# A change to a kernel

A Trainium2 kernel in Tile for eight cores. Each change is traced through the code before it is run; then its result is given, and at the end why.

## The inputs

From the reference program:

~~~python
kernel_name = 'mk_recurrent_d2_jaxref_r8_8caf19'
~~~

The reference program's inputs, by name, type and shape, before any split over the cores:

~~~text
L0_attn_x: bfloat16 [16, 256, 128]
L0_attn_W_w: bfloat16 [384, 128]
L0_attn_W_b: bfloat16 [384]
L0_attn_proj_w: bfloat16 [128, 128]
L0_attn_proj_b: bfloat16 [128]
L0_attn_ln_g: bfloat16 [128]
L0_attn_ln_b: bfloat16 [128]
L0_attn_rpb: bfloat16 [511, 16]
L0_ffn_gate_W: bfloat16 [128, 8]
L0_ffn_gate_b: bfloat16 [8]
L0_ffn_W1: bfloat16 [8, 128, 512]
L0_ffn_b1: bfloat16 [8, 512]
L0_ffn_W2: bfloat16 [8, 512, 128]
L0_ffn_b2: bfloat16 [8, 128]
L1_attn_W_Q: bfloat16 [128, 128]
L1_attn_W_K: bfloat16 [128, 128]
L1_attn_W_V: bfloat16 [128, 128]
L1_ffn_Wr: bfloat16 [128, 8]
L1_ffn_rb: bfloat16 [8]
L1_ffn_W1: bfloat16 [8, 128, 256]
L1_ffn_W2: bfloat16 [8, 256, 128]
L1_ffn_W3: bfloat16 [8, 128, 256]
L1_ffn_Ws1: bfloat16 [128, 256]
L1_ffn_Ws2: bfloat16 [256, 128]
L1_ffn_Ws3: bfloat16 [128, 256]
~~~

## The kernel

This version passes the check below. Parts that the changes do not touch are left out, as marked.

~~~python
import numpy as np
import ml_dtypes
from contextlib import ExitStack
import concourse.bass as bass
import concourse.tile as tile
from concourse import mybir
F32 = mybir.dt.float32
F16 = mybir.dt.float16
BF = mybir.dt.bfloat16
AF = mybir.ActivationFunctionType
ALU = mybir.AluOpType
AX = mybir.AxisListType
PERM = np.arange(256).reshape(128, 2).T.reshape(256)
def input_shard_spec():
    return {"L0_attn_x": (("core_a", "core_b", "hbm"), None, None)}
def _constants():
    p = np.arange(128)
    ident = np.eye(128, dtype=np.float32)
    flip = np.eye(128, dtype=np.float32)[::-1].copy()
    upper = (p[:, None] <= p[None, :]).astype(np.float32)
    cb1 = np.concatenate([ident, flip, upper], axis=1).astype(ml_dtypes.bfloat16)
    n = PERM.astype(np.float64)
# ... lines 23 to 26 left out
    power = np.arange(256, dtype=np.float64) / 512.0
    scale = scale_vec[None, :] ** power[:, None]
    inv_freq = 1.0 / 10000.0 ** (np.arange(64, dtype=np.float64) / 64)
    sinus = np.arange(256, dtype=np.float64)[:, None] * inv_freq[None, :]
    rep = lambda a: np.repeat(a, 2, axis=-1).T[:, PERM]
    tabs = [np.cos(sinus) * scale, np.sin(sinus) * scale, np.cos(sinus) / scale, np.sin(sinus) / scale]
    tabs = np.concatenate([rep(a) for a in tabs], axis=1).astype(np.float16)
    iota = (np.arange(1024) + 1.0).astype(np.float16).reshape(1, 1024)
    masks = np.stack([((p % 32) // 8 == m) for m in range(4)], axis=1)
    prior = np.broadcast_to(np.arange(8, 0, -1), (128, 8))
    eoff = np.broadcast_to(128 * np.arange(8), (128, 8))
    scol = p[:, None] + 1 + 128 * np.arange(8)[None, :]
    ecol = np.broadcast_to(np.arange(8), (128, 8))
    heads = p[:, None] // 8 == np.arange(16)[None, :]
    cf = np.concatenate([masks, prior, eoff, scol, ecol, heads], axis=1).astype(np.float32)
    blk = (np.arange(1024)[None, :] // 128 == np.arange(8)[:, None]).astype(ml_dtypes.bfloat16)
    return cb1, decay, tabs, iota, cf, blk
def kernel(tc, ins, outs):
# ... lines 45 to 49 left out
    with ExitStack() as st:
        st.enter_context(nc.allow_non_contiguous_dma(reason="small parameter loads"))
        st.enter_context(nc.allow_low_precision(reason="bf16 activations"))
        wp = st.enter_context(tc.tile_pool(name="weights", bufs=1))
        sp = st.enter_context(tc.tile_pool(name="work", bufs=2))
        dp = st.enter_context(tc.tile_pool(name="dram", bufs=1, space=bass.MemoryType.DRAM))
        pbig = st.enter_context(tc.tile_pool(name="pbig", bufs=1, space=bass.MemoryType.PSUM))
        pps = st.enter_context(tc.tile_pool(name="pps", bufs=1, space=bass.MemoryType.PSUM))
        turn = {}
        def rt(shape, dt, name, tag, bufs=2):
            k = turn[tag] = turn.get(tag, -1) + 1
            return sp.tile(shape, dt, name=name, tag=f"{tag}_{k % bufs}", bufs=1)
        def big():
            k = turn["big"] = turn.get("big", -1) + 1
            return pbig.tile([128, 1024], F32, name="big", tag=f"big{k % 2}", bufs=1)
        free_banks = [0, 1, 2, 3]
        def ps(dt=F32, hold=False, shape=None):
            k = free_banks.pop(0)
            t = pps.tile(shape or [128, 512 if dt == F32 else 1024], dt, name="ps", tag=f"ps{k}", bufs=1)
            if not hold:
                free_banks.append(k)
                return t
            return t, k
        def give(k):
            free_banks.append(k)
        V, S, G, T = nc.vector, nc.scalar, nc.gpsimd, nc.tensor
# ... lines 76 to 79 left out
        xs = [wp.tile([128, 2, 128], BF, name=f"xs{b}") for b in range(2)]
        cb = wp.tile([128, 384], BF, name="cb")
        ident, flip, upper = cb[:, 0:128], cb[:, 128:256], cb[:, 256:384]
        ww = wp.tile([128, 3, 128], BF, name="ww")
        rp = wp.tile([128, 2, 16], BF, name="rp")
        cf = wp.tile([128, 52], F32, name="cf")
        hm, prior, eoff, scol = cf[:, 0:4], cf[:, 4:12], cf[:, 12:20], cf[:, 20:28]
        wb3 = wp.tile([128, 3], BF, name="wb3")
        gw = wp.tile([128, 8], BF, name="gw")
        iot = wp.tile([128, 1024], F16, name="iot")
        pw = wp.tile([128, 128], BF, name="pw")
        rowp = wp.tile([128, 128], BF, name="rowp")
        blk = wp.tile([128, 1024], BF, name="blk")
        b1 = wp.tile([128, 512], BF, name="b1")
        w1 = wp.tile([128, 8, 512], BF, name="w1")
        w2 = wp.tile([128, 8, 4, 128], BF, name="w2")
        b2 = wp.tile([128, 1024], BF, name="b2")
        wq = wp.tile([128, 128], BF, name="wq")
        wk = wp.tile([128, 128], BF, name="wk")
        wv = wp.tile([128, 128], BF, name="wv")
        wr = wp.tile([128, 8], BF, name="wr")
        tabs = wp.tile([128, 1024], F16, name="tabs")
        dec = wp.tile([128, 512], BF, name="dec")
        m1 = wp.tile([128, 9, 256], BF, name="m1")
        m3 = wp.tile([128, 9, 256], BF, name="m3")
        m2 = wp.tile([128, 9, 2, 128], BF, name="m2")
        EB = wp.tile([128, 16, 256], BF, name="EB")
        erd = dp.tile([16, 384], BF, name="erd")
        rtd = dp.tile([256, 4096], BF, name="rtd")
        ER = wp.tile([16, 384], BF, name="ER")
# ... lines 110 to 112 left out
        def bcast_load(q, name, src, n):
            t = wp.tile([128, n], BF, name=name)
            q(out=t[:], in_=src.rearrange("(o d) -> o d", o=1).broadcast_to([128, n]))
            return t
        MS = tc.manual_schedule
        ET = mybir.EngineType
        with MS(engines={ET.SP}):
# ... lines 120 to 123 left out
            ld(out=cf[:], in_=cf_d[:])
            gb = bcast_load(ld, "gb", ins["L0_ffn_gate_b"], 8)
        sld(out=cb[:], in_=cb_d[:])
        sld(out=wb3[:], in_=ins["L0_attn_W_b"].rearrange("(s p) -> p s", p=128))
# ... lines 128 to 133 left out
        ones = wp.tile([128, 128], BF, name="ones")
        V.memset(ones[:], 1.0)
        fl = wp.tile([128, 69], BF, name="fl")
        nhalf = wp.tile([128, 4], F32, name="nhalf")
# ... lines 138 to 151 left out
        def normalise(dsts, srcs, mv, rs):
            for i, (dst, src) in enumerate(zip(dsts, srcs)):
                V.tensor_scalar(out=dst, in0=src, scalar1=mv[:, i, 0:1], scalar2=rs[:, i : i + 1], op0=ALU.subtract, op1=ALU.mult)
        two = lambda t: [t[:, i, :] for i in range(2)]
        def evac(eng, dst, src):
            if eng == "v":
                V.tensor_copy(out=dst, in_=src)
            else:
                S.copy(out=dst, in_=src)
        def trans(dst, srcs, eng="v", perm=None):
            p = ps(BF)
            n = len(srcs)
            for i, s in enumerate(srcs):
                T.transpose(p[:, i * 128 : (i + 1) * 128], s, ident if perm is None else perm)
            evac(eng, dst, p[:, 0 : n * 128])
        def trans_nat(dst, srcs, eng, perm=None):
            p = ps(BF)
            for i, s in enumerate(srcs):
                T.transpose(p[:, i * 128 : (i + 1) * 128], s, ident if perm is None else perm)
            evac(eng, dst.rearrange("d (p i) -> d i p", i=2), p[:, 0:256].rearrange("d (i p) -> d i p", i=2))
        bc3 = lambda t, n: t.rearrange("p (o e) -> p o e", o=1).broadcast_to([128, n, 8])
        bl3 = lambda t, n: t.rearrange("p (i o) -> p i o", o=1).broadcast_to([128, n, 8])
        def first_max(lv, n, dst, tag):
            mx = rt([128, n], F32, name="mx", tag=tag + "mx")
            V.reduce_max(out=mx[:], in_=lv, axis=AX.X)
            eq = rt([128, n, 8], F32, name="eq", tag=tag + "eq")
            V.tensor_tensor(out=eq[:], in0=lv, in1=bl3(mx[:], n), op=ALU.is_equal)
            V.tensor_mul(out=eq[:], in0=eq[:], in1=bc3(prior, n))
            pm = rt([128, n], F32, name="pm", tag=tag + "pm")
            V.reduce_max(out=pm[:], in_=eq[:], axis=AX.X)
            V.tensor_tensor(out=dst, in0=eq[:], in1=bl3(pm[:], n), op=ALU.is_equal)
        start_order = MS(engines={ET.DVE, ET.Activation, ET.Pool, ET.PE})
        start_order.__enter__()
        isq = float(1.0 / np.sqrt(128.0))
        G.memset(ER[:, 0:128], 0.0)
        G.memset(fl[:, 68:69], 1.0)
        vs = [wp.tile([128, 2, 16, 9], BF, name=f"vs{b}") for b in range(2)]
        xT = [wp.tile([128, 256], BF, name=f"xT{b}") for b in range(2)]
        xn = [wp.tile([128, 2, 128], BF, name=f"xn{b}") for b in range(2)]
        xnT = [wp.tile([128, 256], BF, name=f"xnT{b}") for b in range(2)]
        xnR = [wp.tile([128, 256], BF, name=f"xnR{b}") for b in range(2)]
        qT = [wp.tile([128, 256], BF, name=f"qT{b}") for b in range(2)]
        km = [[wp.tile([128, 256], BF, name=f"km{m}_{b}") for m in range(4)] for b in range(2)]
        h0 = wp.tile([128, 4, 1024], BF, name="h0")
        scr = wp.tile([128, 1], F32, name="scr")
        S.activation(out=scr[:], in_=ones[:, 0:1], func=AF.Exp)
        zer = wp.tile([128, 512], BF, name="zer")
        V.memset(zer[:], 0.0)
        warm, warm_k = ps(hold=True)
        def fill(n):
            for _ in range(n):
                T.matmul(warm[:], lhsT=ones[:], rhs=zer[:], start=True, stop=True)
        def scores0(b, t):
            s_ps = big()
            if t < 4:
                jj, mm = t // 2, t % 2
                for b2 in range(2):
                    for a in range(2):
                        r = slice(32 * (2 * jj + a), 32 * (2 * jj + a) + 32)
                        o = a * 512 + b2 * 256
                        T.matmul(s_ps[:, o : o + 256], lhsT=km[b][2 * mm + b2][r, 128:256], rhs=qT[b][r, :], start=True, stop=True)
                eb = EBv[:, jj, :, mm]
                pat = dict(a=2, b=2)
            else:
                jj = t - 4
                for m in range(4):
                    for a in range(2):
                        r = slice(32 * (2 * jj + a), 32 * (2 * jj + a) + 32)
                        o = a * 512 + m * 128
                        T.matmul(s_ps[:, o : o + 128], lhsT=km[b][m][r, 0:128], rhs=qT[b][r, 128:256], start=True, stop=True)
                eb = EB[:, 8 * jj : 8 * jj + 8, 0:128].rearrange("p (a b) q -> p a b q", a=2)
                pat = dict(a=2, b=4)
            e = rt([128, 1024], BF, name="e", tag="e", bufs=12)
            S.activation(out=e[:], in_=s_ps[:], func=AF.Exp, scale=isq)
            ev = e[:].rearrange("p (a b q) -> p a b q", **pat)
            E0[b][t] = e
            EBT[b][t] = (ev, eb)
        POOL_T = ((0, 1), (0,))
        EBT = [{}, {}]
        E0 = [{}, {}]
        def mask0(b, t):
            ev, eb = EBT[b][t]
            (G if t in POOL_T[b] else V).tensor_mul(out=ev, in0=ev, in1=eb)
        def keys_queries(b, eng):
            p = ps()
            T.matmul(p[:, 0:256], lhsT=wT[:, 0:128], rhs=xnT[b][:], start=True, stop=True)
            T.matmul(p[:, 256:512], lhsT=wT[:, 128:256], rhs=xnR[b][:], start=True, stop=True)
            if eng == "s":
                S.activation(out=qT[b][:], in_=p[:, 0:256], func=AF.Identity, bias=wbf[:, 0:1])
            else:
                V.tensor_scalar_add(out=qT[b][:], in0=p[:, 0:256], scalar1=wbf[:, 0:1])
            kT = rt([128, 256], BF, name="kT", tag="kT")
            V.tensor_scalar_add(out=kT[:], in0=p[:, 256:512], scalar1=wbf[:, 1:2])
            for m in range(4):
                V.tensor_scalar_mul(out=km[b][m][:], in0=kT[:], scalar1=hm[:, m : m + 1])
        def values(b, eng):
            p = ps()
            for i in range(2):
                T.matmul(p[:, i * 128 : (i + 1) * 128], lhsT=xnR[b][:, i * 128 : (i + 1) * 128], rhs=wT[:, 256:384], start=True, stop=True)
            evac(eng, vs[b][:, :, :, 0:8], p[:, 0:256].rearrange("p (i h d) -> p i h d", i=2, h=16))
        fill(8)
        mv0, rs0 = [], []
        for b in range(2):
            mv, rs = stats(two(xs[b]), "s0")
            mv0.append(mv)
            rs0.append(rs)
        for b in range(2):
            G.memset(vs[b][:, :, :, 8:9], 1.0)
        for c in range(4):
            gld(out=b1[32 * c : 32 * c + 8, :], in_=ins["L0_ffn_b1"])
            gld(out=blk[32 * c : 32 * c + 8, :], in_=blk_d[:])
        wbf = wp.tile([128, 3], F32, name="wbf")
        normalise(two(xn[0]), two(xs[0]), mv0[0], rs0[0])
        V.tensor_copy(out=wbf[:], in_=wb3[:])
        wT = wp.tile([128, 384], BF, name="wT")
        trans(xT[0][:], two(xs[0]), "v")
        trans(wT[:], [ww[:, i, :] for i in range(3)], "s")
        trans_nat(xnT[0][:], two(xn[0]), "s")
        trans_nat(xnR[0][:], two(xn[0])[::-1], "s", flip)
        trans(xT[1][:], two(xs[1]), "v")
        normalise(two(xn[1]), two(xs[1]), mv0[1], rs0[1])
        gps = ps()
        T.matmul(gps[:, 0:8], lhsT=ones[:], rhs=gw[:], start=True, stop=True)
        gc = wp.tile([128, 8], F32, name="gc")
        gh = wp.tile([128, 2, 8], BF, name="gh")
        keys_queries(0, "s")
        rps, rps_k = ps(hold=True)
        T.matmul(rps[0:16, 128:256], lhsT=rp[:, 0, :], rhs=flip, start=True, stop=True)
        T.matmul(rps[0:16, 0:128], lhsT=rp[:, 1, :], rhs=flip, start=True, stop=True)
        fill(4)
        V.scalar_tensor_tensor(out=gc[:], in0=gps[:, 0:8], scalar=-1.0 / 128, in1=gw[:], op0=ALU.mult, op1=ALU.add)
        V.tensor_copy(out=gh[:, 0, :], in_=gc[:])
        V.tensor_sub(out=gh[:, 1, :], in0=gc[:], in1=gh[:, 0, :])
        lps, lps_k = ps(hold=True)
        for i in range(4):
            for k in range(2):
                T.matmul(lps[:, i * 8 : i * 8 + 8], lhsT=xT[i // 2][:, (i % 2) * 128 : (i % 2) * 128 + 128], rhs=gh[:, k, :], start=(k == 0), stop=(k == 1))
        rmx = wp.tile([16, 2], F32, name="rmx")
        V.reduce_max(out=rmx[:, 0:1], in_=rps[0:16, 0:256], axis=AX.X)
        ch = wp.tile([16, 1], F32, name="ch")
        lg = wp.tile([128, 4, 8], F32, name="lg")
        gl = lambda i: V.scalar_tensor_tensor(out=lg[:, i, :], in0=lps[:, i * 8 : i * 8 + 8], scalar=rs0[i // 2][:, i % 2 : i % 2 + 1], in1=gb[:], op0=ALU.mult, op1=ALU.add)
        gl(0)
        V.tensor_scalar(out=ch[:], in0=rmx[:, 0:1], scalar1=rps[0:16, 0:1], scalar2=-0.5, op0=ALU.add, op1=ALU.mult)
        for i in range(1, 4):
            gl(i)
        give(lps_k)
        scores0(0, 0)
        S.activation(out=ER[:, 128:384], in_=rps[0:16, 0:256], func=AF.Exp, bias=ch[:], scale=1.0)
        scores0(0, 1)
        fill(2)
        ecol = cf[:, 28:36]
        m8 = wp.tile([128, 4, 8], F32, name="m8r")
        i8 = wp.tile([128, 4, 8], mybir.dt.uint16, name="i8r")
        for i in range(4):
            V.max(out=m8[:, i, :], in_=lg[:, i, :])
        for i in range(4):
            V.max_index(out=i8[:, i, :], in_max=m8[:, i, :], in_values=lg[:, i, :])
        mk = wp.tile([128, 4, 8], BF, name="mk")
        V.tensor_tensor(out=mk[:], in0=bc3(ecol, 4), in1=i8[:, :, 0:1].broadcast_to([128, 4, 8]), op=ALU.is_equal)
        pe2 = wp.tile([128, 2, 4, 8], F32, name="pe2")
        V.tensor_mul(out=pe2[:, 1], in0=mk[:], in1=bc3(eoff, 4))
        cps = ps()
        for i in range(4):
            for i2 in range(i + 1):
                T.matmul(cps[:, i * 8 : i * 8 + 8], lhsT=(upper if i2 == i else ones[:]), rhs=mk[:, i2, :], start=(i2 == 0), stop=(i2 == i))
        V.tensor_reduce(out=rmx[:, 1:2], in_=rps[0:16, 0:256], axis=AX.X, op=ALU.min)
        give(rps_k)
        rg = wp.tile([16, 2], F32, name="rg")
        V.tensor_scalar_add(out=rg[:], in0=rmx[:], scalar1=ch[:])
        rg2 = wp.tile([16, 2], F32, name="rg2")
        V.tensor_scalar(out=rg2[:], in0=rg[:], scalar1=-80.0, scalar2=30.0, op0=ALU.max, op1=ALU.min)
        V.tensor_tensor(out=rg2[:], in0=rg2[:], in1=rg[:], op=ALU.is_equal)
        V.tensor_mul(out=fl[0:16, 68:69], in0=rg2[:, 0:1], in1=rg2[:, 1:2])
        scores0(0, 2)
        V.tensor_mul(out=pe2[:, 0], in0=cps[:, 0:32].rearrange("p (i e) -> p i e", i=4), in1=mk[:])
        po = wp.tile([128, 2, 4], F32, name="po")
        V.reduce_sum(out=po[:], in_=pe2[:], axis=AX.X)
        slot = wp.tile([128, 4], F32, name="slot")
        V.tensor_add(out=slot[:], in0=po[:, 0, :], in1=po[:, 1, :])
        fill(1)
        give(warm_k)
        trans_nat(xnT[1][:], two(xn[1]), "s")
        trans_nat(xnR[1][:], two(xn[1])[::-1], "s", flip)
        Pd = []
        for i in range(4):
            t = wp.tile([128, 1024], BF, name=f"Pd{i}")
            V.tensor_scalar(out=t[:], in0=iot[:], scalar1=slot[:, i : i + 1], scalar2=None, op0=ALU.is_equal)
            Pd.append(t)
        with MS(engines={ET.SP}):
            ld(out=erd[:], in_=ER[:])
            base = erd[:, 1:257]
            for hh in range(2):
                src = bass.AP(tensor=base.tensor, offset=base.offset + hh * 8 * 384, ap=[[1, 128], [384, 8], [1, 256]])
                ld(out=EB[:, hh * 8 : hh * 8 + 8, :], in_=src)
            for e in range(0, 8, 4):
                ld(out=w2[:, e : e + 4], in_=ins["L0_ffn_W2"][e : e + 4].rearrange("e (p c) d -> p e c d", c=4))
            ld(out=b2[:], in_=ins["L0_ffn_b2"].rearrange("e d -> (e d)").rearrange("(o f) -> o f", o=1).broadcast_to([128, 1024]))
            ld(out=rowp[:], in_=ins["L0_attn_proj_b"].rearrange("(o d) -> o d", o=1).broadcast_to([128, 128]))
            lng = bcast_load(ld, "lng", ins["L0_attn_ln_g"], 128)
            lnb = bcast_load(ld, "lnb", ins["L0_attn_ln_b"], 128)
            ld(out=wq[:], in_=ins["L1_attn_W_Q"])
            ld(out=wk[:], in_=ins["L1_attn_W_K"])
            ld(out=wv[:], in_=ins["L1_attn_W_V"])
            ld(out=wr[:], in_=ins["L1_ffn_Wr"])
            rb = bcast_load(ld, "rb", ins["L1_ffn_rb"], 8)
            ld(out=tabs[:], in_=tabs_d[:])
            ld(out=dec[:], in_=decay_d[:])
            ld(out=m3[:, 0:8, :], in_=ins["L1_ffn_W3"].rearrange("e d h -> d e h"))
            ld(out=m1[:, 0:8, :], in_=ins["L1_ffn_W1"].rearrange("e d h -> d e h"))
            ld(out=m2[:, 0:8], in_=ins["L1_ffn_W2"].rearrange("e (p c) d -> p e c d", c=2))
            ld(out=m3[:, 8, :], in_=ins["L1_ffn_Ws3"])
            ld(out=m1[:, 8, :], in_=ins["L1_ffn_Ws1"])
            ld(out=m2[:, 8], in_=ins["L1_ffn_Ws2"].rearrange("(p c) d -> p c d", c=2))
        xps_k = [ps(hold=True) for _ in range(2)]
        xps = [t for t, _ in xps_k]
        for i in range(4):
            for hf in range(2):
                T.matmul(xps[hf][:], lhsT=xn[i // 2][:, i % 2, :], rhs=Pd[i][:, hf * 512 : hf * 512 + 512], start=(i == 0), stop=(i == 3))
            if i == 1:
                scores0(0, 3)
                scores0(0, 4)
        xe = [wp.tile([128, 512], BF, name=f"xe{hf}") for hf in range(2)]
        evac("v", xe[0][:], xps[0][:])
        evac("v", xe[1][:], xps[1][:])
        for _, k in xps_k:
            give(k)
        scores0(0, 5)
        values(0, "v")
        pob = wp.tile([128, 2, 4], BF, name="pob")
        V.tensor_copy(out=pob[:], in_=po[:])
        V.tensor_scalar(out=fl[:, 64:68], in0=po[:, 0, :], scalar1=128.5, scalar2=None, op0=ALU.is_lt)
        w1v = w1[:].rearrange("p e (q c) -> p e c q", c=4)
        def experts_in(hf, c2):
            hs = slice(hf * 512, hf * 512 + 512)
            hp = big()
            for cc in range(2):
                c = 2 * c2 + cc
                r = slice(32 * c, 32 * c + 8)
                T.matmul(hp[:, cc * 512 : cc * 512 + 512], lhsT=b1[r, :].rearrange("e (q c) -> e c q", c=4)[:, c, :], rhs=blk[r, hs], start=True, stop=True, skip_group_check=True)
            for cc in range(2):
                for e4 in range(4):
                    e = hf * 4 + e4
                    o = cc * 512 + e4 * 128
                    T.matmul(hp[:, o : o + 128], lhsT=w1v[:, e, 2 * c2 + cc, :], rhs=xe[hf][:, e4 * 128 : e4 * 128 + 128], start=False, stop=True, skip_group_check=True)
            S.activation(out=h0[:, 2 * c2 : 2 * c2 + 2, hs], in_=hp[:].rearrange("p (c s) -> p c s", c=2), func=AF.Gelu)
        projT = wp.tile([128, 128], BF, name="projT")
        lng2 = wp.tile([128, 128], BF, name="lng2")
        lnb2 = wp.tile([128, 128], BF, name="lnb2")
        brow = wp.tile([128, 128], BF, name="brow")
        def proj_consts():
            trans(projT[:], [pw[:]], "v")
            yield
            G.tensor_scalar_mul(out=lng2[:], in0=lng[:], scalar1=0.5)
            G.tensor_scalar_mul(out=lnb2[:], in0=lnb[:], scalar1=0.5)
            bps = ps()
            T.matmul(bps[:, 0:128], lhsT=wb3[:, 2:3].broadcast_to([128, 128]), rhs=projT[:], start=True, stop=True)
            V.tensor_add(out=brow[:], in0=bps[:, 0:128], in1=rowp[:])
            yield
        bc = lambda t: t[:].rearrange("p (o d) -> p o d", o=1).broadcast_to([128, 2, 128])
        def project0(xn_, on, gates, dst):
            y, y_k = ps(hold=True)
# ... lines 414 to 428 left out
            for i in range(2):
                V.scalar_tensor_tensor(out=yc[:, i, :], in0=yv[:, i, :], scalar=mv[:, i, 0:1], in1=ga[:, i, :], op0=ALU.subtract, op1=ALU.mult)
            give(y_k)
            yield
            for i in range(2):
                V.scalar_tensor_tensor(out=dst[:, i, :], in0=yc[:, i, :], scalar=rs[:, i : i + 1], in1=gx[:, i, :], op0=ALU.mult, op1=ALU.add)
            yield
        def attention0(b, on):
            o_ps, o_k = ps(hold=True, shape=[128, 2, 2, 8, 9])
            rc = rt([128, 2, 2, 8], F32, name="rc", tag="rc")
            def near(h):
                j, m = h // 4, h % 4
                e0 = E0[b][(j // 2) * 2 + m // 2]
                o0 = (j % 2) * 512 + (m % 2) * 256
                T.matmul(o_ps[:, h // 8, 0, h % 8, :], lhsT=e0[:, o0 : o0 + 128], rhs=vs[b][:, 1, h, :], start=False, stop=True, skip_group_check=True)
                T.matmul(o_ps[:, h // 8, 1, h % 8, :], lhsT=e0[:, o0 + 128 : o0 + 256], rhs=vs[b][:, 1, h, :], start=False, stop=True, skip_group_check=True)
# ... lines 445 to 462 left out
            for jj in range(2):
                cl = rt([128, 2, 8], F32, name="cl", tag="cl")
                V.tensor_scalar(out=cl[:], in0=o_ps[:, jj, :, :, 8], scalar1=1e-17, scalar2=1e35, op0=ALU.max, op1=ALU.min)
                V.tensor_tensor(out=fl[:, 32 * b + 16 * jj : 32 * b + 16 * jj + 16].rearrange("p (i h) -> p i h", i=2), in0=cl[:], in1=o_ps[:, jj, :, :, 8], op=ALU.is_equal)
            give(o_k)
            yield
        def gate(fo_ap, xs_):
            th = rt([128, 256], BF, name="th", tag="th")
            S.activation(out=th[:], in_=fo_ap, func=AF.Tanh, scale=0.5)
            g2 = rt([128, 2, 128], BF, name="g2", tag="g2")
            V.scalar_tensor_tensor(out=g2[:].rearrange("p i d -> p (i d)"), in0=th[:], scalar=1.0, in1=fo_ap, op0=ALU.add, op1=ALU.mult)
            ga = rt([128, 2, 128], BF, name="ga", tag="ga")
            G.tensor_mul(out=ga[:], in0=g2[:], in1=bc(lng2))
            G.tensor_mul(out=g2[:], in0=g2[:], in1=bc(lnb2))
            gx = rt([128, 2, 128], F32, name="gx", tag="gx")
            G.tensor_add(out=gx[:], in0=g2[:], in1=xs_)
            return ga, gx
        x1 = [wp.tile([128, 2, 128], F32, name=f"x1_{b}") for b in range(2)]
        PT = wp.tile([128, 8, 512], BF, name="PT")
        ye = [wp.tile([128, 512], BF, name=f"ye{hf}") for hf in range(2)]
        sl16 = wp.tile([128, 512], F16, name="sl16")
        def places():
            slb = ps()
            for i in range(4):
                for k in range(2):
                    T.matmul(slb[:, i * 128 : i * 128 + 128], lhsT=pob[:, k, i : i + 1].broadcast_to([128, 128]), rhs=ident, start=(k == 0), stop=(k == 1))
            evac("v", sl16[:], slb[:])
            yield
            for e in range(8):
                V.tensor_scalar(out=PT[:, e, :], in0=sl16[:], scalar1=scol[:, e : e + 1], scalar2=None, op0=ALU.is_equal)
                if e % 4 == 3:
                    yield
        def experts_mid(hf):
            yp, y_k = ps(hold=True)
            for e4 in range(4):
                e = hf * 4 + e4
                for c in range(4):
                    T.matmul(yp[:, e4 * 128 : e4 * 128 + 128], lhsT=h0[:, c, e * 128 : e * 128 + 128], rhs=w2[:, e, c, :], start=(c == 0), stop=(c == 3))
                if e4 == 1:
                    yield
            V.tensor_add(out=ye[hf][:], in0=yp[:], in1=b2[:, hf * 512 : hf * 512 + 512])
            give(y_k)
            yield
        def experts_out(b, fo):
            for i in range(2 * b, 2 * b + 2):
                for e in range(8):
                    T.matmul(fo[:, i * 128 : i * 128 + 128], lhsT=PT[:, e, i * 128 : i * 128 + 128], rhs=ye[e // 4][:, (e % 4) * 128 : (e % 4) * 128 + 128], start=(e == 0), stop=(e == 7))
        wrot = wp.tile([128, 2, 128], BF, name="wrot")
        def rotated():
            for i, w in enumerate((wq, wk)):
                src = w[:].rearrange("p (h two) -> p h two", two=2)
                dst = wrot[:, i, :].rearrange("p (h two) -> p h two", two=2)
                G.tensor_scalar_mul(out=dst[:, :, 0], in0=src[:, :, 1], scalar1=-1.0)
                G.tensor_copy(out=dst[:, :, 1], in_=src[:, :, 0])
        m1v = m1[:].rearrange("p e (q c) -> p e c q", c=2)
        m3v = m3[:].rearrange("p e (q c) -> p e c q", c=2)
        n1 = [wp.tile([128, 2, 128], BF, name=f"n1_{b}") for b in range(2)]
        nT = [wp.tile([128, 256], BF, name=f"nT{b}") for b in range(2)]
        wg = [wp.tile([128, 2, 8], F32, name=f"wg{b}") for b in range(2)]
        s1 = [wp.tile([128, 2, 128], BF, name=f"s1_{b}") for b in range(2)]
        xw = [wp.tile([128, 8, 256], BF, name=f"xw{b}") for b in range(2)]
        def norm1(b):
            x1t = two(x1[b])
            mv, rs = stats(x1t, "s1")
            yield
            normalise(two(n1[b]), x1t, mv, rs)
            trans(nT[b][:], two(n1[b]), "s")
            yield
        def route1(b):
            lp = ps()
            for i in range(2):
                T.matmul(lp[:, i * 8 : i * 8 + 8], lhsT=nT[b][:, i * 128 : i * 128 + 128], rhs=wr[:], start=True, stop=True)
            wide = lambda n, dt=F32: rt([128, 2, 8], dt, name=n, tag=n)
            l, lr, m8, ma, df, th = wide("l"), wide("lr"), wide("m8"), wide("ma"), wide("df"), wide("thr")
            i8 = wide("i8", mybir.dt.uint16)
            lv = lp[:, 0:16].rearrange("p (i e) -> p i e", i=2)
            V.scalar_tensor_tensor(out=lr[:], in0=lv, scalar=isq, in1=bc3(rb[:], 2), op0=ALU.mult, op1=ALU.add)
            V.tensor_scalar_mul(out=l[:], in0=lv, scalar1=isq)
            yield
            for i in range(2):
                V.max(out=m8[:, i, :], in_=lr[:, i, :])
            for i in range(2):
                V.max_index(out=i8[:, i, :], in_max=m8[:, i, :], in_values=lr[:, i, :])
            yield
            e2 = rt([128, 2, 2, 8], F32, name="e2", tag="e2")
            V.tensor_tensor(
                out=e2[:], in0=ecol.rearrange("p (a k e) -> p a k e", a=1, k=1).broadcast_to([128, 2, 2, 8]),
                in1=i8[:, :, 0:2].rearrange("p i (k o) -> p i k o", o=1).broadcast_to([128, 2, 2, 8]), op=ALU.is_equal,
            )
            yield
            V.tensor_add(out=ma[:], in0=e2[:, :, 0, :], in1=e2[:, :, 1, :])
            yield
            V.tensor_mul(out=df[:], in0=ma[:], in1=l[:])
            yield
            dl = rt([128, 2], F32, name="dl", tag="dl")
            V.reduce_sum(out=dl[:], in_=df[:], axis=AX.X)
            yield
            V.scalar_tensor_tensor(out=df[:], in0=bl3(dl[:], 2), scalar=-0.5, in1=l[:], op0=ALU.mult, op1=ALU.add)
            S.activation(out=th[:], in_=df[:], func=AF.Tanh)
            V.tensor_scalar_mul(out=ma[:], in0=ma[:], scalar1=0.5)
            yield
            V.scalar_tensor_tensor(out=wg[b][:], in0=th[:], scalar=1.0, in1=ma[:], op0=ALU.add, op1=ALU.mult)
            yield
        def scaled(w_ap, tokens, dst, eng):
            dg = rt([128, 8, 128], BF, name="dg", tag="dg")
            G.affine_select(
                out=dg[:], in_=w_ap.rearrange("p (e o) -> p e o", o=1).broadcast_to([128, 8, 128]),
                compare_op=ALU.is_equal, fill=0.0, base=0, pattern=[[0, 8], [-1, 128]], channel_multiplier=1,
            )
            for hf in range(2):
                p = ps()
                T.matmul(p[:], lhsT=tokens, rhs=dg[:, hf * 4 : hf * 4 + 4, :], start=True, stop=True)
                evac("v" if hf == eng else "s", dst[:, hf * 4 : hf * 4 + 4, :], p[:].rearrange("p (e t) -> p e t", e=4))
        def weigh1(b):
            t = rt([128, 8, 128], BF, name="dg", tag="dg")
            for e in range(8):
                V.tensor_scalar_mul(out=t[:, e, :], in0=n1[b][:, 0, :], scalar1=wg[b][:, 0, e : e + 1])
            p = ps(BF)
            for e in range(8):
                T.transpose(p[:, e * 128 : e * 128 + 128], t[:, e, :], ident)
            S.copy(out=xw[b][:, :, 0:128], in_=p[:].rearrange("p (e t) -> p e t", e=8))
            yield
            scaled(wg[b][:, 1, :], n1[b][:, 1, :], xw[b][:, :, 128:256], 2)
            yield
        qk1 = [[wp.tile([128, 256], BF, name=f"qk{i}_{b}") for i in range(2)] for b in range(2)]
        def rope1(b):
            for i, (w, tab) in enumerate(((wq, qtab), (wk, ktab))):
                p = ps()
                T.matmul(p[:, 0:256], lhsT=w[:], rhs=nT[b][:], start=True, stop=True)
                T.matmul(p[:, 256:512], lhsT=wrot[:, i, :], rhs=nT[b][:], start=True, stop=True)
                t = rt([128, 512], BF, name="qkt", tag="qkt")
                V.tensor_mul(out=t[:], in0=p[:], in1=tab)
                yield
                G.tensor_add(out=qk1[b][i][:], in0=t[:, 0:256], in1=t[:, 256:512])
                yield
        def mix1(b):
            q, k = qk1[b]
            s_ps, s_k = ps(hold=True)
            for i in range(2):
                T.matmul(s_ps[:, i * 256 : i * 256 + 256], lhsT=q[:, i * 128 : i * 128 + 128], rhs=k[:], start=True, stop=True)
            yield
            mx = rt([128, 2], F32, name="mx1", tag="mx1")
            V.reduce_max(out=mx[:], in_=s_ps[:].rearrange("p (i k) -> p i k", i=2), axis=AX.X, negate=True)
            yield
            pe = rt([128, 2, 256], BF, name="pe", tag="pe")
            sm = rt([128, 2], F32, name="sm", tag="sm")
            for i in range(2):
                S.activation(out=pe[:, i, :], in_=s_ps[:, i * 256 : i * 256 + 256], func=AF.Exp, bias=mx[:, i : i + 1], scale=1.0, accum_out=sm[:, i : i + 1])
            give(s_k)
            vp = ps()
            for i in range(2):
                T.matmul(vp[:, i * 128 : i * 128 + 128], lhsT=nT[b][:, i * 128 : i * 128 + 128], rhs=wv[:], start=True, stop=True)
            v = rt([128, 2, 128], BF, name="v", tag="v")
            S.copy(out=v[:].rearrange("p i d -> p (i d)"), in_=vp[:, 0:256])
            G.tensor_mul(out=pe[:], in0=pe[:], in1=decay)
            yield
            rc = rt([128, 2], F32, name="rc1", tag="rc1")
            V.reciprocal(out=rc[:], in_=sm[:])
            pT = rt([128, 2, 256], BF, name="pT", tag="pT")
            trans(pT[:].rearrange("p a q -> p (a q)"), [pe[:, i, k * 128 : k * 128 + 128] for k in range(2) for i in range(2)], "v")
            yield
            op = ps()
            for i in range(2):
                for k2 in range(2):
                    T.matmul(op[:, i * 128 : i * 128 + 128], lhsT=pT[:, k2, i * 128 : i * 128 + 128], rhs=v[:, k2, :], start=(k2 == 0), stop=(k2 == 1))
            for i in range(2):
                S.activation(out=s1[b][:, i, :], in_=op[:, i * 128 : i * 128 + 128], func=AF.Copy, scale=rc[:, i : i + 1])
            yield
        def run(*gens):
            gens = list(gens)
            while gens:
                for g in list(gens):
                    if next(g, g) is g:
                        gens.remove(g)
        def chain(*gens):
            for g in gens:
                yield from g
        def first1(b):
            run(norm1(b))
            run(route1(b), rope1(b))
        flag = wp.tile([1, 1], mybir.dt.int32, name="flag")
        def check():
            fps = ps()
            T.matmul(fps[0:1, 0:69], lhsT=ones[:, 0:1], rhs=fl[:], start=True, stop=True)
            fsum = wp.tile([1, 1], F32, name="fsum")
            V.reduce_sum(out=fsum[:], in_=fps[0:1, 0:69], axis=AX.X)
            V.tensor_scalar(out=flag[:], in0=fsum[:], scalar1=8831.5, scalar2=None, op0=ALU.is_lt)
        def wait(n):
            for _ in range(n):
                yield
        on0 = [wp.tile([128, 2, 128], BF, name=f"on0_{b}") for b in range(2)]
        fo_t = []
        pl = places()
        at = [attention0(b, on0[b][:]) for b in range(2)]
        gts = [[None, None] for b in range(2)]
        pj = [project0(xn[b], on0[b], gts[b], x1[b]) for b in range(2)]
        md = [experts_mid(hf) for hf in range(2)]
        def do_gate(b):
            ga, gx = gate(fo_t[0][:, b * 256 : b * 256 + 256], xs[b][:])
            gts[b][0], gts[b][1] = ga, gx
        mask0(0, 0)
        mask0(0, 1)
        experts_in(0, 0)
        keys_queries(1, "v")
        experts_in(0, 1)
        values(1, "v")
        next(pl)
        pc = proj_consts()
        next(pc)
        mask0(0, 4)
        mask0(0, 2)
        experts_in(1, 0)
        next(pc)
        mask0(0, 3)
        mask0(0, 5)
        rotated()
        experts_in(1, 1)
        scores0(1, 0)
        mask0(1, 0)
        next(pl)
        next(md[0])
        next(md[0])
        next(pl)
        for _ in range(6):
            next(at[0])
        scores0(1, 1)
        next(md[1])
        next(md[1])
        scores0(1, 4)
        next(at[0])
        next(at[0])
        mask0(1, 1)
        scores0(1, 5)
        fo_h = ps(hold=True)
        fo_t.append(fo_h[0])
        experts_out(0, fo_t[0])
        next(pj[0])
        next(at[0])
        scores0(1, 2)
        next(pj[0])
        mask0(1, 4)
        experts_out(1, fo_t[0])
        do_gate(0)
        scores0(1, 3)
        mask0(1, 5)
        for _ in range(4):
            next(at[1])
        mask0(1, 2)
        next(at[1])
        do_gate(1)
        give(fo_h[1])
        mask0(1, 3)
        next(at[1])
        next(pj[0])
        nm = norm1(0)
        next(pj[0])
        next(at[1])
        next(at[1])
        next(nm)
        next(at[1])
        check()
        run(pj[1], chain(nm, route1(0)), chain(wait(3), rope1(0)))
        fv = nc.values_load(flag[0:1, 0:1], min_val=0, max_val=1)
        def fallback():
            un = lambda shape, dt, name: rt(shape, dt, name=name, tag=name, bufs=1)
            xsu, xnu, mku = un([128, 512], BF, "xsu"), un([128, 512], BF, "xnu"), un([128, 32], BF, "mku")
            xnTu, xnRu, x1u = un([128, 512], BF, "xnTu"), un([128, 512], BF, "xnRu"), un([128, 512], F32, "x1u")
            for b in range(2):
                sl = slice(b * 256, b * 256 + 256)
                G.tensor_copy(out=xsu[:, sl], in_=xs[b][:].rearrange("p i d -> p (i d)"))
                G.tensor_copy(out=xnu[:, sl], in_=xn[b][:].rearrange("p i d -> p (i d)"))
                G.tensor_copy(out=xnTu[:, sl], in_=xnT[b][:])
                G.tensor_copy(out=xnRu[:, sl], in_=xnR[b][:])
            G.tensor_copy(out=mku[:], in_=mk[:].rearrange("p i e -> p (i e)"))
            mka = un([128, 2, 256], F32, "mka")
            rbase = ins["L0_attn_rpb"]
            for k in range(2):
                G.memset(mka[:, k, :], 0.0)
                G.affine_select(out=mka[:, k, :], in_=mka[:, k, :], compare_op=ALU.is_ge, fill=-3e38, base=255 - 128 * k, pattern=[[-1, 256]], channel_multiplier=-1)
                nc.sync.dma_start(
                    out=rtd[k * 128 : k * 128 + 128, :].rearrange("p (k h) -> p k h", h=16),
                    in_=bass.AP(tensor=rbase.tensor, offset=rbase.offset + k * 128 * 16, ap=[[16, 128], [16, 256], [1, 16]]),
                )
            with tc.For_i(0, 2) as bi:
                xsc, xnc, xTc, xRc = [un([128, 256], BF, n) for n in ("xsc", "xnc", "xTc", "xRc")]
# ... lines 748 to 763 left out
                with tc.For_i(0, 2) as bq:
# ... lines 765 to 769 left out
                    with tc.For_i(0, 4) as j:
# ... lines 771 to 782 left out
                        lo = un([128, 4, 256], F32, "lo")
                        V.scalar_tensor_tensor(out=lo[:], in0=s_ps[:].rearrange("p (m k) -> p m k", m=4), scalar=isq, in1=pr[:], op0=ALU.mult, op1=ALU.add)
                        V.tensor_add(out=lo[:], in0=lo[:], in1=mkq[:].rearrange("p (o k) -> p o k", o=1).broadcast_to([128, 4, 256]))
                        mx = un([128, 4], F32, "smx")
                        wide = lambda t: t[:].rearrange("p (m o) -> p m o", o=1).broadcast_to([128, 4, 256])
                        V.reduce_max(out=mx[:], in_=lo[:], axis=AX.X)
                        V.tensor_sub(out=lo[:], in0=lo[:], in1=wide(mx))
                        V.tensor_scalar_max(out=lo[:], in0=lo[:], scalar1=-1e4)
                        S.activation(out=lo[:], in_=lo[:], func=AF.Exp)
                        sm = un([128, 4], F32, "ssm")
                        V.reduce_sum(out=sm[:], in_=lo[:], axis=AX.X)
                        V.reciprocal(out=sm[:], in_=sm[:])
                        V.tensor_mul(out=pr[:], in0=lo[:], in1=wide(sm))
# ... lines 796 to 813 left out
                with tc.For_i(0, 4) as c:
# ... lines 815 to 822 left out
                    hc = un([128, 256], BF, "hc")
                    S.activation(out=hc[:], in_=hp[:, 0:256], func=AF.Gelu)
                    V.tensor_copy(out=h[:, bass.ds(c * 256, 256)], in_=hc[:])
                fo = un([128, 256], F32, "fos")
                with tc.For_i(0, 2) as i:
# ... lines 828 to 839 left out
                    fi = un([128, 128], F32, "fi")
                    V.reduce_sum(out=fi[:], in_=pr[:].rearrange("p e d -> p d e"), axis=AX.X)
                    V.tensor_copy(out=fo[:, bass.ds(i * 128, 128)], in_=fi[:])
                gates = gate(fo[:], xsc[:].rearrange("p (i d) -> p i d", i=2))
                x1c = un([128, 2, 128], F32, "x1c")
                run(project0(xnc[:].rearrange("p (i d) -> p i d", i=2), on, gates, x1c))
                V.tensor_copy(out=x1u[:, bass.ds(bi * 256, 256)], in_=x1c[:].rearrange("p i d -> p (i d)"))
            for b in range(2):
# ... lines 848 to 852 left out
        def ffn1(b):
            acc, acc_k = ps(hold=True)
            sls = {}
            def gate_part(g0_, ng):
                vb = big()
                for e in range(g0_, g0_ + ng):
                    for c in range(2):
                        o = (e - g0_) * 512 + c * 256
                        T.matmul(vb[:, o : o + 256], lhsT=m3v[:, e, c, :], rhs=nT[b][:], start=True, stop=True)
                sl = rt([128, 1024], BF, name="e", tag="e", bufs=12)
                S.activation(out=sl[:, 0 : ng * 512], in_=vb[:, 0 : ng * 512], func=AF.Silu)
                for e in range(g0_, g0_ + ng):
                    sls[e] = sl[:, (e - g0_) * 512 : (e - g0_) * 512 + 512]
            def up_part(e):
                ub = ps()
                for c in range(2):
                    T.matmul(ub[:, c * 256 : c * 256 + 256], lhsT=m1v[:, e, c, :], rhs=(xw[b][:, e, :] if e < 8 else nT[b][:]), start=True, stop=True)
                hh = rt([128, 2, 256], BF, name="hh", tag="hh", bufs=3)
                V.tensor_mul(out=hh[:].rearrange("p c t -> p (c t)"), in0=ub[:], in1=sls[e])
                return hh
            def down_part(e, hh):
                for i in range(2):
                    for c in range(2):
                        T.matmul(acc[:, i * 128 : i * 128 + 128], lhsT=hh[:, c, i * 128 : i * 128 + 128], rhs=m2[:, e, c, :], start=(e == 8 and c == 0 and i == 0), stop=(e == 7 and c == 1), skip_group_check=True)
# ... lines 877 to 880 left out
            for e in (8, 0, 1, 2, 3, 4, 5, 6, 7):
                hh = up_part(e)
                if e in (0, 2, 4):
                    gate_part(e + 2, 2)
                if prev is not None:
                    down_part(*prev)
                prev = (e, hh)
                yield
            down_part(*prev)
            gg = rt([128, 2, 128], BF, name="gg", tag="gg")
            S.activation(out=gg[:].rearrange("p i d -> p (i d)"), in_=acc[:, 0:256], func=AF.Silu)
            give(acc_k)
            yield
            V.tensor_mul(out=s1[b][:], in0=s1[b][:], in1=gg[:])
            V.tensor_add(out=mine[b][:].rearrange("p (i d) -> p i d", i=2), in0=s1[b][:], in1=x1[b][:])
            cc.remote_dma_broadcast_einops(every[b][:], mine[b][:], remote_sem=cc.sems[b], repeat="R p f -> S p R f")
            yield
        mine = [wp.tile([128, 256], BF, name=f"mine{b}") for b in range(2)]
        every = [wp.tile([128, 8, 256], BF, name=f"every{b}") for b in range(2)]
        with tc.collective(replica_groups=[list(range(8))], shared_outs=[every[0][:], every[1][:]], sems=2) as cc:
            with MS(engines={ET.DVE, ET.Activation, ET.Pool, ET.PE}):
                f0, f1 = ffn1(0), ffn1(1)
                next(f0)
                nm = norm1(1)
                next(nm)
                w0, x0 = weigh1(0), mix1(0)
                next(w0)
                next(f0)
                next(x0)
                next(w0)
                next(nm)
                run(f0, chain(route1(1), weigh1(1)), rope1(1), x0)
                run(f1, mix1(1))
            ov = out.rearrange("(r b) (p i) d -> b p r (i d)", b=2, i=2)
            for b in range(2):
                cc.wait_inc(cc.sems[b], 16, acquire=[every[b][:]])
                for g in range(2):
                    (nc.sync if g else nc.scalar).dma_start(out=ov[b][:, 4 * g : 4 * g + 4, :], in_=every[b][:, 4 * g : 4 * g + 4, :])
~~~

## The check

Each version is built for the chip and then run in the instruction-level simulator with its race detector on. The run must end, and the outputs must be finite and agree with the reference within bounds. A version can fail by a data race, a semaphore race, a deadlock, NaN or inf, wrong values, a read of memory that it has not written, or a refusal by the build. The simulator fills memory that was never written with NaN and refuses most reads of bytes that still belong to an earlier tile. Tile gives a tile its slot at its first write; tiles of one tag take their slots in the order in which the code first writes them, while other ready work may be reordered; a deadlock over slots is found when the kernel is built.

## Change 1, to the kernel above

~~~diff
--- before.py
+++ after.py
@@ -282,24 +282,22 @@
         V.scalar_tensor_tensor(out=gc[:], in0=gps[:, 0:8], scalar=-1.0 / 128, in1=gw[:], op0=ALU.mult, op1=ALU.add)
         V.tensor_copy(out=gh[:, 0, :], in_=gc[:])
         V.tensor_sub(out=gh[:, 1, :], in0=gc[:], in1=gh[:, 0, :])
+        rmx = wp.tile([16, 2], F32, name="rmx")
+        V.reduce_max(out=rmx[:, 0:1], in_=rps[0:16, 0:256], axis=AX.X)
+        ch = wp.tile([16, 1], F32, name="ch")
+        V.tensor_scalar(out=ch[:], in0=rmx[:, 0:1], scalar1=rps[0:16, 0:1], scalar2=-0.5, op0=ALU.add, op1=ALU.mult)
+        scores0(0, 0)
+        S.activation(out=ER[:, 128:384], in_=rps[0:16, 0:256], func=AF.Exp, bias=ch[:], scale=1.0)
+        scores0(0, 1)
         lps, lps_k = ps(hold=True)
         for i in range(4):
             for k in range(2):
                 T.matmul(lps[:, i * 8 : i * 8 + 8], lhsT=xT[i // 2][:, (i % 2) * 128 : (i % 2) * 128 + 128], rhs=gh[:, k, :], start=(k == 0), stop=(k == 1))
-        rmx = wp.tile([16, 2], F32, name="rmx")
-        V.reduce_max(out=rmx[:, 0:1], in_=rps[0:16, 0:256], axis=AX.X)
-        ch = wp.tile([16, 1], F32, name="ch")
+        fill(2)
         lg = wp.tile([128, 4, 8], F32, name="lg")
-        gl = lambda i: V.scalar_tensor_tensor(out=lg[:, i, :], in0=lps[:, i * 8 : i * 8 + 8], scalar=rs0[i // 2][:, i % 2 : i % 2 + 1], in1=gb[:], op0=ALU.mult, op1=ALU.add)
-        gl(0)
-        V.tensor_scalar(out=ch[:], in0=rmx[:, 0:1], scalar1=rps[0:16, 0:1], scalar2=-0.5, op0=ALU.add, op1=ALU.mult)
-        for i in range(1, 4):
-            gl(i)
+        for i in range(4):
+            V.scalar_tensor_tensor(out=lg[:, i, :], in0=lps[:, i * 8 : i * 8 + 8], scalar=rs0[i // 2][:, i % 2 : i % 2 + 1], in1=gb[:], op0=ALU.mult, op1=ALU.add)
         give(lps_k)
-        scores0(0, 0)
-        S.activation(out=ER[:, 128:384], in_=rps[0:16, 0:256], func=AF.Exp, bias=ch[:], scale=1.0)
-        scores0(0, 1)
-        fill(2)
         ecol = cf[:, 28:36]
         m8 = wp.tile([128, 4, 8], F32, name="m8r")
         i8 = wp.tile([128, 4, 8], mybir.dt.uint16, name="i8r")
@@ -315,20 +313,13 @@
         for i in range(4):
             for i2 in range(i + 1):
                 T.matmul(cps[:, i * 8 : i * 8 + 8], lhsT=(upper if i2 == i else ones[:]), rhs=mk[:, i2, :], start=(i2 == 0), stop=(i2 == i))
-        V.tensor_reduce(out=rmx[:, 1:2], in_=rps[0:16, 0:256], axis=AX.X, op=ALU.min)
-        give(rps_k)
-        rg = wp.tile([16, 2], F32, name="rg")
-        V.tensor_scalar_add(out=rg[:], in0=rmx[:], scalar1=ch[:])
-        rg2 = wp.tile([16, 2], F32, name="rg2")
-        V.tensor_scalar(out=rg2[:], in0=rg[:], scalar1=-80.0, scalar2=30.0, op0=ALU.max, op1=ALU.min)
-        V.tensor_tensor(out=rg2[:], in0=rg2[:], in1=rg[:], op=ALU.is_equal)
-        V.tensor_mul(out=fl[0:16, 68:69], in0=rg2[:, 0:1], in1=rg2[:, 1:2])
         scores0(0, 2)
         V.tensor_mul(out=pe2[:, 0], in0=cps[:, 0:32].rearrange("p (i e) -> p i e", i=4), in1=mk[:])
         po = wp.tile([128, 2, 4], F32, name="po")
         V.reduce_sum(out=po[:], in_=pe2[:], axis=AX.X)
         slot = wp.tile([128, 4], F32, name="slot")
         V.tensor_add(out=slot[:], in0=po[:, 0, :], in1=po[:, 1, :])
+        scores0(0, 3)
         fill(1)
         give(warm_k)
         trans_nat(xnT[1][:], two(xn[1]), "s")
@@ -363,13 +354,20 @@
             ld(out=m3[:, 8, :], in_=ins["L1_ffn_Ws3"])
             ld(out=m1[:, 8, :], in_=ins["L1_ffn_Ws1"])
             ld(out=m2[:, 8], in_=ins["L1_ffn_Ws2"].rearrange("(p c) d -> p c d", c=2))
+        V.tensor_reduce(out=rmx[:, 1:2], in_=rps[0:16, 0:256], axis=AX.X, op=ALU.min)
+        give(rps_k)
+        rg = wp.tile([16, 2], F32, name="rg")
+        V.tensor_scalar_add(out=rg[:], in0=rmx[:], scalar1=ch[:])
+        rg2 = wp.tile([16, 2], F32, name="rg2")
+        V.tensor_scalar(out=rg2[:], in0=rg[:], scalar1=-80.0, scalar2=30.0, op0=ALU.max, op1=ALU.min)
+        V.tensor_tensor(out=rg2[:], in0=rg2[:], in1=rg[:], op=ALU.is_equal)
+        V.tensor_mul(out=fl[0:16, 68:69], in0=rg2[:, 0:1], in1=rg2[:, 1:2])
         xps_k = [ps(hold=True) for _ in range(2)]
         xps = [t for t, _ in xps_k]
         for i in range(4):
             for hf in range(2):
                 T.matmul(xps[hf][:], lhsT=xn[i // 2][:, i % 2, :], rhs=Pd[i][:, hf * 512 : hf * 512 + 512], start=(i == 0), stop=(i == 3))
             if i == 1:
-                scores0(0, 3)
                 scores0(0, 4)
         xe = [wp.tile([128, 512], BF, name=f"xe{hf}") for hf in range(2)]
         evac("v", xe[0][:], xps[0][:])
@@ -639,7 +637,8 @@
                 yield from g
         def first1(b):
             run(norm1(b))
-            run(route1(b), rope1(b))
+            run(route1(b))
+            S.activation(out=scr[:], in_=ones[:, 0:1], func=AF.Silu)
         flag = wp.tile([1, 1], mybir.dt.int32, name="flag")
         def check():
             fps = ps()
@@ -647,6 +646,13 @@
             fsum = wp.tile([1, 1], F32, name="fsum")
             V.reduce_sum(out=fsum[:], in_=fps[0:1, 0:69], axis=AX.X)
             V.tensor_scalar(out=flag[:], in0=fsum[:], scalar1=8831.5, scalar2=None, op0=ALU.is_lt)
+        def both(*gens):
+            gens = list(gens)
+            while gens:
+                for g in list(gens):
+                    if next(g, g) is g:
+                        gens.remove(g)
+                yield
         def wait(n):
             for _ in range(n):
                 yield
@@ -687,8 +693,8 @@
             next(at[0])
         scores0(1, 1)
         next(md[1])
+        scores0(1, 4)
         next(md[1])
-        scores0(1, 4)
         next(at[0])
         next(at[0])
         mask0(1, 1)
@@ -696,14 +702,14 @@
         fo_h = ps(hold=True)
         fo_t.append(fo_h[0])
         experts_out(0, fo_t[0])
+        scores0(1, 2)
         next(pj[0])
         next(at[0])
-        scores0(1, 2)
+        mask0(1, 4)
         next(pj[0])
-        mask0(1, 4)
+        scores0(1, 3)
         experts_out(1, fo_t[0])
         do_gate(0)
-        scores0(1, 3)
         mask0(1, 5)
         for _ in range(4):
             next(at[1])
@@ -713,15 +719,18 @@
         give(fo_h[1])
         mask0(1, 3)
         next(at[1])
-        next(pj[0])
-        nm = norm1(0)
+        S.activation(out=scr[:], in_=ones[:, 0:1], func=AF.Silu)
         next(pj[0])
         next(at[1])
         next(at[1])
+        next(pj[1])
+        next(pj[0])
+        nm = norm1(0)
+        next(at[1])
         next(nm)
-        next(at[1])
+        next(pj[1])
         check()
-        run(pj[1], chain(nm, route1(0)), chain(wait(3), rope1(0)))
+        run(chain(nm, route1(0)), pj[1])
         fv = nc.values_load(flag[0:1, 0:1], min_val=0, max_val=1)
         def fallback():
             un = lambda shape, dt, name: rt(shape, dt, name=name, tag=name, bufs=1)
@@ -903,14 +912,15 @@
                 next(f0)
                 nm = norm1(1)
                 next(nm)
-                w0, x0 = weigh1(0), mix1(0)
+                w0, x0, x1_ = weigh1(0), mix1(0), mix1(1)
                 next(w0)
                 next(f0)
-                next(x0)
+                r0, r1 = rope1(0), rope1(1)
                 next(w0)
                 next(nm)
-                run(f0, chain(route1(1), weigh1(1)), rope1(1), x0)
-                run(f1, mix1(1))
+                next(r0)
+                run(chain(both(r0, r1), both(x0, x1_)), chain(route1(1), weigh1(1)), f0)
+                run(f1)
             ov = out.rearrange("(r b) (p i) d -> b p r (i d)", b=2, i=2)
             for b in range(2):
                 cc.wait_inc(cc.sems[b], 16, acquire=[every[b][:]])
~~~

### Trace

1. Hunks in order.
   - Hunk 1 puts the `rmx`/`ch` work, `scores0(0, 0)`, the `ER` exponential and `scores0(0, 1)` before the `lps` matmuls. `gl` becomes a loop. It touches `rps`, `lps` and tags `big0`/`big1`.
   - Hunk 2 removes the minimum of `rps`, `give(rps_k)` and the `rg` work, and adds `scores0(0, 3)`.
   - Hunk 3 puts that block back just before the `xps` allocation and drops the later `scores0(0, 3)`.
   - Hunk 4: `first1` loses `rope1` and gains a Silu into `scr`.
   - Hunk 5 adds the generator `both`.
   - Hunks 6 to 8 reorder `scores0(1, 4)`, `scores0(1, 2)`, `scores0(1, 3)`, `pj[0]`, `pj[1]`, `at[1]` and `nm`, add a Silu, and take `rope1(0)` out of the run.
   - Hunk 9 interleaves both ropes, then both mixes, with `f0` in the collective block.

2. Is a held bank popped, or does `free_banks` run empty, in hunks 1 to 3? By hand: `warm` takes 0, leaving [1,2,3]. The five transposes take 1, 2, 3, 1, 2. `gps` takes 3 and `keys_queries` takes 1, leaving [2,3,1]. `rps` holds 2 and `lps` holds 3, leaving [1]. Between those holds and `give(lps_k)` only `big()` is used. After the give the list is [1,3]; `cps` takes 1, leaving [3,1]; `give(warm_k)` makes [3,1,0]. The two `trans_nat` calls take 3 and 1, leaving [0,3,1]. `give(rps_k)` makes [0,3,1,2], and the `xps` pair takes 0 and 3. The list is never empty, and bank 2 is not reused while `rps` is live.

3. Who waits on whom there? `lps` reuses the bank of `gps`, whose reader (`gc`) comes earlier in the code. `trans_nat` on bank 3 follows the four `lg` reads, and the one on bank 1 follows the `pe2` read of `cps`. `ch` is written before the `ER` activation, and `rmx[:, 0:1]` before `ch`. PE reaches `scores0(0, 0)` after `km[0]` and `qT[0]` are written by `keys_queries(0, "s")`. Every wait points backwards in the code, so in-order engines find no cycle.

4. Does anything consume the moved results too early? `rmx[:, 1:2]`, `rg` and `rg2` feed only `fl[0:16, 68:69]`, read in `check()`, much later. `ER` is still written before `ld(out=erd[:], in_=ER[:])`. `rps` is read by VectorE and ScalarE in one bank. The Trainium skill's PSUM page says even two reads collide there, and Tile serialises same-bank accesses of two engines. The removed lambda `gl` has no other printed use.

5. `big` and `e` slots: the score calls for core batch 0 still run 0 to 5, using `big0`, `big1` alternately, each released by an earlier exponential. The calls for batch 1 run 0, 1, 4, 5, 2, 3, as before. With 12 `e` slots, the twelve tiles occupy e_0 to e_11. `mask0(1, 4)`, `mask0(1, 5)`, `mask0(1, 2)` and `mask0(1, 3)` each follow their score call.

6. Counts of `at` and `pj`. `at[0]` gets 6+2+1 = 9 advances, unchanged. `at[1]` gets 4, 1, 1, 2, 1 = 9, also unchanged, with the last before `check()`. `pj[0]` gets 4 before `next(nm)`, as before, and `norm1(0)` does not execute at its creation. `pj[1]` now advances first after eight advances of `at[1]`, and again after the ninth. `pj[0]` has exactly that relation to `at[0]`, so `on0[1]` is complete at the same point of the generator.

7. Can `pj[0]` and `pj[1]` overlap? `pj[1]` starts between the third and fourth advance of `pj[0]`. The tail prints `give(y_k)`, `yield`, the final write and `yield`; the old code read `x1[0]` after four advances, so the bank is back by the third. Held banks then are at most `o_ps` of batch 1 and `y` of batch 1. The two sets of `ga`/`gx` have two slots and were already both live. The tiles of lines 414 to 428 and the body of `stats` are left out; no conclusion is drawn from them beyond the default of two slots in `rt`.

8. `first1` and `rope1`: does any path reach `mix1` without `qk1`? Both ropes now run after the fallback in the unconditional collective block, on `nT[0]` and `nT[1]`. `wrot` comes from `rotated()`. `nT[1]` is written by the second `next(nm)`, ahead of `rope1(1)`. `fallback` is partly left out, but its rope results would have been recomputed here anyway. Silu writes `scr`, which nothing reads.

9. Slots in the last block. `qkt` has two: r0 takes one first. In round 1 r0 adds from it and r1 takes the other; in round 2 r0 takes its first slot again, already consumed, while r1 adds; round 3 mirrors this. `mx1`, `pe`, `sm`, `v`, `rc1` and `pT` get one tile per mix, two in all, for two slots. `dg` alternates within `weigh1`. No slot is reassigned while an older user remains in the code.

10. Banks in the last block: `acc` plus two `s_ps` make three held, leaving one. `ub`, `vp`, `op`, `lp`, the `scaled` tiles and the transposes all finish with their bank before any yield, so sharing that one bank only serialises them.

11. Is `s1[0]` written before `f0` multiplies it? Rope has 4 yields, mix has 5. After one advance of r0, `both(r0, r1)` yields in rounds 1 to 5: r0 ends in round 4, r1 ends in round 5, and that round still yields. Mix steps run in rounds 6 to 10, so `s1[0]` is written in round 10.

12. For `f0`, lines 877 to 880 are left out. In the passing code its second advance preceded the second `next(w0)`, which first writes `xw[0][:, :, 128:256]`, so expert 0 could not have been reached by then. At the earliest, expert 0 is in round 1, expert 7 in round 8, the `gg` activation in round 9, and `V.tensor_mul(out=s1[b][:], ...)` in round 10. `run` advances the list in order, and the rope/mix chain is listed first, so the write precedes the read by position within round 10. A further unseen yield would only delay `f0`.

13. `f1` starts after the run is exhausted. `route1(1)` has 8 yields and `weigh1(1)` has 2, so `xw[1]`, and likewise `s1[1]`, are complete. The name `x1_` does not shadow `x1`, and `both` is defined before use.

14. Weighing: no fault follows from a printed line. The riskiest access is the read of `s1[0]` in `f0` in round 10, closed by `run(chain(both(r0, r1), both(x0, x1_)), chain(route1(1), weigh1(1)), f0)`, which places the mixes ahead of `f0`. The remaining doubt is the hidden part of `project0`, now overlapped across batches. The forecast is a pass.

Verdict before the run: it passes the check (chance of passing: 88 in 100).

### Result

The version passed the check.

## Why change 1 passed

A near version read memory that it had not written, or went out of bounds:

~~~text
concourse.bass_interp.WorkerFailure: Worker process crashed during simulation: 1 (exit code 1), 2 (exit code 1), 3 (exit code 1), 4 (exit code 1), 5 (exit code 1), 6 (exit code 1), 7 (exit code 1), 8 (exit code 1)
Worker 1 raised RuntimeError: Attempt to read data for sbuf tensor s1_0_473 (id: 117) accessed memory that's uninitialized
(The other workers' errors are in this exception's `raised`, and on stderr.)
~~~

From that version to this one:

~~~diff
--- before.py
+++ after.py
@@ -647,4 +647,11 @@
             V.reduce_sum(out=fsum[:], in_=fps[0:1, 0:69], axis=AX.X)
             V.tensor_scalar(out=flag[:], in0=fsum[:], scalar1=8831.5, scalar2=None, op0=ALU.is_lt)
+        def both(*gens):
+            gens = list(gens)
+            while gens:
+                for g in list(gens):
+                    if next(g, g) is g:
+                        gens.remove(g)
+                yield
         def wait(n):
             for _ in range(n):
@@ -913,5 +920,5 @@
                 next(nm)
                 next(r0)
-                run(f0, chain(route1(1), weigh1(1)), chain(r0, r1, wait(1), x0, x1_))
+                run(chain(both(r0, r1), both(x0, x1_)), chain(route1(1), weigh1(1)), f0)
                 run(f1)
             ov = out.rearrange("(r b) (p i) d -> b p r (i d)", b=2, i=2)
~~~

The easiest place to break was the multiply in `f0`, `V.tensor_mul(out=s1[b][:], in0=s1[b][:], in1=gg[:])`. It must be traced after `mix1(0)` writes `s1[0]`, because a read traced first has no earlier writer to wait for. That rule comes from the code order and from the message.

Here `both(r0, r1)` fills rounds 1 to 5 and the mix steps of `both(x0, x1_)` run in rounds 6 to 10. `mix1(0)` writes `s1[0]` in its fifth advance, round 10. By the count of step 12, `f0` comes to its multiply in round 10 at the earliest, and `run(chain(both(r0, r1), both(x0, x1_)), chain(route1(1), weigh1(1)), f0)` lists it last.

The near version ran `chain(r0, r1, wait(1), x0, x1_)` with `f0` first. There `r0` and `r1` occupy rounds 1 to 7, the end of `r1` with `wait(1)` takes round 8, and `x0` starts in round 9, so `s1[0]` is written only in round 13. The multiply in round 10 reads it unwritten, which is the message's `s1_0_473`.

In the passing kernel, `rope1(0)` was done earlier and `x0` had one advance before `run`, so the write fell in round 4.

Whether `both` with `f0` listed first would fail is not run; by the count it would.

On a chip. No chip run of this version is shown, and a pass in the simulator leaves that open.

The trace in hindsight. Steps 11 and 12 decided it: the write of `s1[0]` falls in round 10 and its read, by the count, no earlier, and the list order settles a tie. The recount of banks, advances and yields agrees; Step 12 inferred the start of `f0` from an ordering in the passing code, since lines of `ffn1` are left out; the near version's message fits that count. Step 7 rested partly on the left-out part of `project0`. The result settles that doubt in the simulator only.

To carry over. When generators that share a buffer are regrouped under a round-robin runner, count the advance at which the writer stores and the reader loads; if both fall in one round, check the order of the argument list.
